# A change to a kernel

A Trainium2 kernel in raw Bass. Each change is traced through the code before it is run; then its result is given, and at the end why.

## The inputs

From the reference program:

~~~python
kernel_name = 'mk_flamingo_gated_d1_seqx_r4_35ea8f'
~~~

The reference program's inputs, by name, type and shape:

~~~text
x: float32 [2, 512, 1024]
ctx_4096: float32 [2, 1024, 1024]
g_xattn: float32 [1]
g_ffn: float32 [1]
L0_xattn_x1_scale: float32 [1]
L0_xattn_x1_zp: float32 [1]
L0_xattn_x2_scale: float32 [1]
L0_xattn_x2_zp: float32 [1]
L0_ffn_W: float32 [1024, 1024]
L0_ffn_b: float32 [1024]
L0_ffn_A: float32 [8, 16, 1024]
L0_ffn_B: float32 [8, 1024, 16]
L0_ffn_router_W: float32 [8, 1024]
L0_ffn_router_b: float32 [8]
~~~

## The kernel

This version passes the check below.

~~~python
from contextlib import ExitStack
import concourse.bass as bass
from concourse import mybir
P = 128
F32 = mybir.dt.float32
F32R = mybir.dt.float32r
F16 = mybir.dt.float16
U8 = mybir.dt.uint8
ALU = mybir.AluOpType
ACT = mybir.ActivationFunctionType
AX_X = mybir.AxisListType.X
LN_EPS = 1e-5
Q_MID = 128
Q_START = 34 + 144 + 1
LORA_SCALING = 2.0
S1, Z1, S2, Z2, GX, GF = range(6)
def gated_block(nc, x, ctx, scalars, w_t, a_t, b_t, bias, router_t, router_b, out):
    B, S, D = x.shape
    O = w_t.shape[1]
    ER = a_t.shape[1]
    E = router_t.shape[1]
    R = ER // E
    K = D // P
    TB = S // P
    T = B * TB
    NH = O // 512
    HB = K // NH
    Q_ROWS = S - 1 - Q_START
    XS = T - 1
    assert (P, ER, NH, TB, B) == (128, 128, 2, 4, 2) and D == O
    q_cols = [(max(Q_START - j * P, 0), min(S - 1 - j * P, P)) for j in range(TB)]
    q_tiles = [j for j in range(TB) if q_cols[j][1] > q_cols[j][0]]
    with ExitStack() as stack:
        def sb(name, shape, dt=F32):
            return stack.enter_context(nc.sbuf_tensor(name, shape, dt))
        def ps(name, shape, dt=F32):
            return stack.enter_context(nc.psum_tensor(name, shape, dt))
        def sem(name):
            return stack.enter_context(nc.semaphore(name))
        x_sb = sb("x_sb", [P, XS, D])
        raw = sb("raw", [P, 4, 1024])
        ctx_u8 = sb("ctx_u8", [P, 2, D], U8)
        ctx_q = sb("ctx_q", [P, K, D], F16)
        ctx_colsum = sb("ctx_colsum", [P, D], F16)
        xq_u8 = sb("xq_u8", [P, D], U8)
        xq_rows = sb("xq_rows", [P, D], F16)
        xq_t = sb("xq_t", [P, TB, K, P], F16)
        corr = sb("corr", [P, D])
        w_hi = sb("w_hi", [P, K, O], F32R)
        w_lo = sb("w_lo", [P, K, O], F32R)
        a_hi = sb("a_hi", [P, K, ER], F32R)
        a_lo = sb("a_lo", [P, K, ER], F32R)
        b_hi = sb("b_hi", [P, O], F32R)
        b_lo = sb("b_lo", [P, O], F32R)
        xhat = sb("xhat", [P, D])
        xt_hi = sb("xt_hi", [P, TB, K, P], F32R)
        xt_lo = sb("xt_lo", [P, TB, K, P], F32R)
        t_hi = sb("t_hi", [P, S], F32R)
        t_lo = sb("t_lo", [P, S], F32R)
        gbias = sb("gbias", [P, O])
        router_sb = sb("router_sb", [P, K, E])
        rb_sb = sb("rb_sb", [1, E])
        ident16 = sb("ident16", [P, P], F16)
        ident32 = sb("ident32", [P, P])
        ones16 = sb("ones16", [P, P], F16)
        one32 = sb("one32", [1, 1])
        neg_half = sb("neg_half", [P, 1])
        mid_neg = sb("mid_neg", [P, 1])
        par = sb("par", [P, 6])
        inv_s = sb("inv_s", [P, 2])
        inv_in = sb("inv_in", [P, 2])
        neg_inv = sb("neg_inv", [P, 1])
        th = sb("th", [P, 2])
        gain = sb("gain", [P, 4])
        gtmp = sb("gtmp", [P, 1])
        dz = sb("dz", [P, 2])
        stats = sb("stats", [P, 2 * T, NH, 6])
        mv = sb("mv", [P, 2 * T, 2])
        var_eps = sb("var_eps", [P, 2 * T])
        rstd = sb("rstd", [P, 2 * T])
        q_scale = sb("q_scale", [P, T])
        q_mean = sb("q_mean", [P, T])
        q_bias = sb("q_bias", [P, T])
        row_sum = sb("row_sum", [P, T])
        row_corr = sb("row_corr", [P, T])
        q_part = sb("q_part", [P, len(q_tiles), K])
        q_sum = sb("q_sum", [P, K])
        z_row = sb("z_row", [1, E])
        z_nmax = sb("z_nmax", [1, 1])
        z_exp = sb("z_exp", [1, E])
        z_tot = sb("z_tot", [1, 1])
        z_inv = sb("z_inv", [1, 1])
        route_row = sb("route_row", [1, ER])
        route = sb("route", [P, 1])
        acc = [[ps(f"acc{s}{n}", [P, 512]) for n in range(NH)] for s in range(2)]
        tr = [ps(f"tr{h}", [P, 512]) for h in range(2)]
        t_ps = ps("t_ps", [P, 512])
        misc = ps("misc", [P, 512])
        logits_ps = misc[0:1, 0:E]
        route_ps = misc[:, 64:65]
        x_in = [sem(f"x_in{t}") for t in range(T)]
        raw_in = [sem(f"raw_in{s}") for s in range(4)]
        par_in = sem("par_in")
        bias_in = sem("bias_in")
        router_in = sem("router_in")
        rb_in = sem("rb_in")
        out_done = sem("out_done")
        ident_set = sem("ident_set")
        consts_set = sem("consts_set")
        inv_ready = sem("inv_ready")
        th_ready = sem("th_ready")
        gsteps = sem("gsteps")
        stats_done = sem("stats_done")
        mv_done = sem("mv_done")
        var_ready = sem("var_ready")
        rstd_ready = sem("rstd_ready")
        coef_step = sem("coef_step")
        coef_ready = sem("coef_ready")
        xq_u8_ready = sem("xq_u8_ready")
        xq_rows_ready = sem("xq_rows_ready")
        xq_tr = sem("xq_tr")
        xq_t_ready = sem("xq_t_ready")
        ctx_u8_ready = sem("ctx_u8_ready")
        ctx_q_ready = sem("ctx_q_ready")
        colsum_done = sem("colsum_done")
        c_ps = sem("c_ps")
        corr_ready = sem("corr_ready")
        row_corr_ready = sem("row_corr_ready")
        x_corrected = sem("x_corrected")
        p1_done = sem("p1_done")
        x1_done = sem("x1_done")
        xhat_ready = sem("xhat_ready")
        xt_ps = sem("xt_ps")
        xt_hi_ready = sem("xt_hi_ready")
        xt_lo_ready = sem("xt_lo_ready")
        w_hi_ready = sem("w_hi_ready")
        w_lo_done = sem("w_lo_done")
        w_lo_dve = sem("w_lo_dve")
        gbias_ready = sem("gbias_ready")
        xb_ready = sem("xb_ready")
        tt_ps = sem("tt_ps")
        q_ready = sem("q_ready")
        logits_done = sem("logits_done")
        z_ready = sem("z_ready")
        nmax_ready = sem("nmax_ready")
        exp_ready = sem("exp_ready")
        z_inv_ready = sem("z_inv_ready")
        route_row_ready = sem("route_row_ready")
        route_done = sem("route_done")
        route_ready = sem("route_ready")
        t_hi_ready = sem("t_hi_ready")
        t_lo_ready = sem("t_lo_ready")
        p2_done = sem("p2_done")
        final_done = sem("final_done")
        halfk = K // 2
        w_view = w_t.rearrange("(k p) o -> p k o", p=P)
        a_view = a_t.rearrange("(k p) r -> p k r", p=P)
        a_pieces = [(a_view[:, h * halfk:(h + 1) * halfk, :], a_hi[:, h * halfk:(h + 1) * halfk, :],
                     a_lo[:, h * halfk:(h + 1) * halfk, :]) for h in range(2)]
        pieces = [(w_view[:, 2 * kk:2 * kk + 2, n * 512:(n + 1) * 512],
                   w_hi[:, 2 * kk:2 * kk + 2, n * 512:(n + 1) * 512],
                   w_lo[:, 2 * kk:2 * kk + 2, n * 512:(n + 1) * 512])
                  for n in range(NH) for kk in range(K // 2)]
        pieces += a_pieces
        pieces += [(b_t[:, n * 512:(n + 1) * 512], b_hi[:, n * 512:(n + 1) * 512],
                    b_lo[:, n * 512:(n + 1) * 512]) for n in range(NH)]
        NPIECES = len(pieces)
        W_HALF = K // 2
        W_PIECES = NH * W_HALF
        BY_DVE = (6,)
        def use_of_ctx(c):
            return c if c < K else c + NPIECES
        def use_of_piece(i):
            return K + i
        def raw_piece(i):
            u = use_of_piece(i) % 4
            src = pieces[i][0]
            if len(src.shape) == 3:
                m = src.shape[1]
                return raw[:, u, 0:m * src.shape[2]].rearrange("p (m n) -> p m n", m=m)
            return raw[:, u, 0:src.shape[1]]
        def wait_low(eng, i):
            eng.wait_ge(w_lo_done, len([m for m in range(i + 1) if m not in BY_DVE]))
            if [m for m in BY_DVE if m <= i]:
                eng.wait_ge(w_lo_dve, len([m for m in BY_DVE if m <= i]))
        block = stack.enter_context(nc.Block())
        @block.sync
        def _(sp):
            def load_x(t):
                sp.dma_start(x_sb[:, t % XS, :], x[t // TB, (t % TB) * P:(t % TB + 1) * P, :]).then_inc(x_in[t], 16)
            def load_ctx(c):
                u = use_of_ctx(c)
                if K > c >= 4:
                    sp.wait_ge(ctx_u8_ready, c - 3)
                if c >= K:
                    if c - K < 4:
                        wait_low(sp, NPIECES - 4 + c - K)
                    else:
                        sp.wait_ge(ctx_u8_ready, c - 3)
                sp.dma_start(raw[:, u % 4, :], ctx[c // K, (c % K) * P:(c % K + 1) * P, :]).then_inc(raw_in[u % 4], 16)
            def load_piece(i):
                if i < 4:
                    sp.wait_ge(ctx_u8_ready, K - 3 + i)
                else:
                    wait_low(sp, i - 4)
                sp.dma_start(raw_piece(i), pieces[i][0]).then_inc(raw_in[use_of_piece(i) % 4], 16)
            sp.dma_start(par[:, :], scalars.broadcast_to([P, 6])).then_inc(par_in, 16)
            load_x(0)
            load_ctx(0)
            load_x(1)
            for c in range(1, 5):
                load_ctx(c)
            load_x(2)
            for c in range(5, 7):
                load_ctx(c)
            load_x(3)
            load_ctx(7)
            for i in range(NPIECES):
                load_piece(i)
                if i == W_PIECES:
                    sp.dma_start(router_sb[:, :, :], router_t.rearrange("(k p) e -> p k e", p=P)).then_inc(router_in, 16)
                    sp.dma_start(rb_sb[:, :], router_b).then_inc(rb_in, 16)
                    sp.dma_start(gbias[:, :], bias.broadcast_to([P, O])).then_inc(bias_in, 16)
            for t in range(TB, XS):
                load_x(t)
            for c in range(K, B * K):
                load_ctx(c)
            def store(t):
                for n in range(NH):
                    sp.wait_ge(final_done, NH * t + n + 1)
                    sl = slice(n * 512, (n + 1) * 512)
                    sp.dma_start(out[t // TB, (t % TB) * P:(t % TB + 1) * P, sl],
                                 x_sb[:, t % XS, sl]).then_inc(out_done, 16)
            store(0)
            sp.wait_ge(out_done, 16 * NH)
            load_x(XS)
            for t in range(1, T):
                store(t)
            sp.wait_ge(out_done, 16 * NH * T)
        @block.gpsimd
        def _(pool):
            nc.gpsimd.memset(neg_half[:, :], -0.5).then_inc(consts_set, 1)
            nc.gpsimd.memset(mid_neg[:, :], -float(Q_MID)).then_inc(consts_set, 1)
            nc.gpsimd.memset(ident16[:, :], 0.0).then_inc(ident_set, 1)
            nc.gpsimd.memset(ident32[:, :], 0.0).then_inc(ident_set, 1)
            nc.gpsimd.memset(ones16[:, :], 1.0).then_inc(consts_set, 1)
            nc.gpsimd.memset(one32[:, :], 1.0).then_inc(consts_set, 1)
            pool.wait_ge(ident_set, 2)
            for m in (ident16, ident32):
                nc.gpsimd.affine_select(out=m[:, :], in_=m[:, :], compare_op=ALU.not_equal, fill=1.0, base=0,
                                        pattern=[[-1, P]], channel_multiplier=1).then_inc(ident_set, 1)
            pool.wait_ge(consts_set, 1)
            def rsqrt(i, n):
                pool.wait_ge(var_ready, n + 1)
                nc.gpsimd.tensor_tensor(rstd[:, i:i + 1], var_eps[:, i:i + 1], neg_half[:, :],
                                        ALU.pow).then_inc(rstd_ready, 1)
            def piece_low(i):
                u = use_of_piece(i)
                pool.wait_ge(w_hi_ready, i + 1)
                pool.wait_ge(raw_in[u % 4], 16 * (u // 4 + 1))
                nc.gpsimd.tensor_tensor(pieces[i][2], raw_piece(i), pieces[i][1].bitcast(F32),
                                        ALU.subtract).then_inc(w_lo_done, 1)
            def add_bias(t):
                pool.wait_ge(xhat_ready, t + 1)
                nc.gpsimd.tensor_tensor(x_sb[:, t % XS, :], x_sb[:, t % XS, :], gbias[:, :], ALU.add).then_inc(xb_ready, 1)
            for n in range(TB):
                rsqrt(n, n)
            piece_low(0)
            piece_low(1)
            rsqrt(T + 0, TB)
            piece_low(2)
            rsqrt(T + 1, TB + 1)
            piece_low(3)
            piece_low(4)
            rsqrt(T + 2, TB + 2)
            piece_low(5)
            piece_low(7)
            rsqrt(T + 3, TB + 3)
            rsqrt(TB, T)
            for i in range(W_PIECES, NPIECES):
                piece_low(i)
            pool.wait_ge(gbias_ready, 1)
            add_bias(0)
            for n in (1, 2):
                rsqrt(TB + n, T + n)
            add_bias(1)
            add_bias(2)
            rsqrt(TB + 3, T + 3)
            add_bias(3)
            for t in range(TB, T):
                rsqrt(T + t, T + t)
                add_bias(t)
        @block.scalar
        def _(act):
            def quantise_x(t):
                act.wait_ge(coef_ready, t + 1)
                act.wait_ge(x_in[t], 16)
                if t >= 1:
                    act.wait_ge(xq_rows_ready, t)
                nc.scalar.activation(xq_u8[:, :], x_sb[:, t % XS, :], ACT.Identity, bias=q_bias[:, t:t + 1],
                                     scale=q_scale[:, t:t + 1]).then_inc(xq_u8_ready, 1)
                act.wait_ge(xq_u8_ready, t + 1)
                if t >= 1:
                    act.wait_ge(xq_tr, t)
                nc.scalar.activation(xq_rows[:, :], xq_u8[:, :], ACT.Identity, bias=mid_neg[:, :],
                                     accum_out=row_sum[:, t:t + 1]).then_inc(xq_rows_ready, 1)
            def quantise_ctx(c):
                u = use_of_ctx(c)
                act.wait_ge(raw_in[u % 4], 16 * (u // 4 + 1))
                if c >= 2:
                    act.wait_ge(ctx_q_ready, c - 1)
                nc.scalar.activation(ctx_u8[:, c % 2, :], raw[:, u % 4, :], ACT.Identity, bias=par[:, Z2:Z2 + 1],
                                     scale=inv_s[:, 1:2]).then_inc(ctx_u8_ready, 1)
            def piece_high(i):
                u = use_of_piece(i)
                act.wait_ge(raw_in[u % 4], 16 * (u // 4 + 1))
                nc.scalar.activation(pieces[i][1], raw_piece(i), ACT.Copy).then_inc(w_hi_ready, 1)
            def xt_high(t):
                for h in range(2):
                    act.wait_ge(xt_ps, 2 * t + h + 1)
                    nc.scalar.activation(xt_hi[:, t % TB, h * HB:(h + 1) * HB, :],
                                         tr[h][:, :].rearrange("p (k r) -> p k r", r=P),
                                         ACT.Copy).then_inc(xt_hi_ready, 1)
            def correction(b):
                for n in range(NH):
                    act.wait_ge(c_ps, NH * b + n + 1)
                    if n == 0 and b:
                        act.wait_ge(x_corrected, TB * b)
                    nc.scalar.activation(corr[:, n * 512:(n + 1) * 512], (misc, t_ps)[n][:, :], ACT.Copy,
                                         scale=gain[:, 1:2]).then_inc(corr_ready, 1)
            def scaled_bias():
                act.wait_ge(bias_in, 16)
                act.wait_ge(th_ready, 1)
                nc.scalar.activation(gbias[:, :], gbias[:, :], ACT.Copy, scale=th[:, 1:2]).then_inc(gbias_ready, 1)
            def router_exp(b):
                act.wait_ge(nmax_ready, b + 1)
                nc.scalar.activation(z_exp[:, :], z_row[:, :], ACT.Exp, bias=z_nmax[:, :],
                                     accum_out=z_tot[:, :]).then_inc(exp_ready, 1)
            act.wait_ge(par_in, 16)
            nc.scalar.activation(th[:, :], par[:, GX:GF + 1], ACT.Tanh).then_inc(th_ready, 1)
            act.wait_ge(inv_ready, 1)
            act.wait_ge(consts_set, 2)
            quantise_ctx(0)
            quantise_x(0)
            quantise_ctx(1)
            quantise_x(1)
            for c in range(2, K):
                quantise_ctx(c)
            quantise_x(2)
            act.wait_ge(gsteps, 6)
            correction(0)
            quantise_x(3)
            for i in range(4):
                piece_high(i)
            xt_high(0)
            piece_high(4)
            piece_high(5)
            xt_high(1)
            piece_high(6)
            piece_high(7)
            xt_high(2)
            for i in range(W_PIECES, NPIECES):
                piece_high(i)
            xt_high(3)
            scaled_bias()
            quantise_x(4)
            quantise_ctx(K)
            quantise_ctx(K + 1)
            router_exp(0)
            for c in range(K + 2, K + 4):
                quantise_ctx(c)
            quantise_x(5)
            for c in range(K + 4, 2 * K):
                quantise_ctx(c)
            quantise_x(6)
            correction(1)
            quantise_x(7)
            for t in range(TB, T):
                xt_high(t)
            router_exp(1)
        @block.vector
        def _(dve):
            def statistics(i, t, n):
                for h in range(NH):
                    nc.vector.bn_stats(stats[:, i, h, :], x_sb[:, t % XS, h * 512:(h + 1) * 512]).then_inc(stats_done, 1)
                dve.wait_ge(stats_done, NH * (n + 1))
                nc.vector.bn_aggr(mv[:, i, :], stats[:, i, :, :].rearrange("p h s -> p (h s)")).then_inc(mv_done, 1)
                dve.wait_ge(mv_done, n + 1)
                nc.vector.tensor_scalar(var_eps[:, i:i + 1], mv[:, i, 1:2], LN_EPS, None,
                                        ALU.add).then_inc(var_ready, 1)
            def ln1_stats(t, n):
                dve.wait_ge(x_in[t], 16)
                statistics(t, t, n)
            def ln1_coef(t, n):
                dve.wait_ge(rstd_ready, n + 1)
                nc.vector.tensor_scalar(q_scale[:, t:t + 1], rstd[:, t:t + 1], inv_s[:, 0:1], None, ALU.mult)
                nc.vector.tensor_scalar(q_mean[:, t:t + 1], rstd[:, t:t + 1], mv[:, t, 0:1], neg_inv[:, :],
                                        ALU.mult, ALU.mult).then_inc(coef_step, 1)
                dve.wait_ge(coef_step, t + 1)
                nc.vector.tensor_scalar(q_bias[:, t:t + 1], q_mean[:, t:t + 1], par[:, Z1:Z1 + 1], None,
                                        ALU.add).then_inc(coef_ready, 1)
            def transposed_xq(t):
                dve.wait_ge(xq_tr, t + 1)
                nc.vector.tensor_copy(xq_t[:, t % TB, :, :],
                                      tr[t % 2][:, :].bitcast(F16).rearrange("p (k r) -> p k r", r=P)
                                      ).then_inc(xq_t_ready, 1)
            def centre_ctx(c):
                k, b = c % K, c // K
                dve.wait_ge(ctx_u8_ready, c + 1)
                if k == 0 and b:
                    dve.wait_ge(p1_done, TB * b)
                nc.vector.tensor_scalar(ctx_q[:, k, :], ctx_u8[:, c % 2, :], -float(Q_MID), None,
                                        ALU.add).then_inc(ctx_q_ready, 1)
            def sum_ctx(c):
                k, b = c % K, c // K
                if k == 0:
                    return
                assert b
                dve.wait_ge(ctx_q_ready, c + 1)
                if k == 1 and b:
                    dve.wait_ge(c_ps, NH * b)
                if k >= 2:
                    dve.wait_ge(colsum_done, k - 1)
                nc.vector.tensor_tensor(ctx_colsum[:, :], ctx_q[:, 0, :] if k == 1 else ctx_colsum[:, :],
                                        ctx_q[:, k, :], ALU.add).then_inc(colsum_done, 1)
            def correct_x(t):
                dve.wait_ge(xq_rows_ready, t + 1)
                nc.vector.tensor_scalar(row_corr[:, t:t + 1], row_sum[:, t:t + 1], gain[:, 2:3], gain[:, 3:4],
                                        ALU.mult, ALU.add).then_inc(row_corr_ready, 1)
                dve.wait_ge(row_corr_ready, t + 1)
                dve.wait_ge(corr_ready, NH * (t // TB + 1))
                nc.vector.scalar_tensor_tensor(out=x_sb[:, t % XS, :], in0=x_sb[:, t % XS, :], scalar=row_corr[:, t:t + 1],
                                               in1=corr[:, :], op0=ALU.add, op1=ALU.add).then_inc(x_corrected, 1)
            def attention_out(t):
                dve.wait_ge(x_corrected, t + 1)
                dve.wait_ge(p1_done, t + 1)
                for n in range(NH):
                    sl = x_sb[:, t % XS, n * 512:(n + 1) * 512]
                    nc.vector.scalar_tensor_tensor(out=sl, in0=acc[t % 2][n][:, :], scalar=gain[:, 0:1], in1=sl,
                                                   op0=ALU.mult, op1=ALU.add).then_inc(x1_done, 1)
            def ln2_stats(t, n):
                dve.wait_ge(x1_done, NH * (t + 1))
                statistics(T + t, t, n)
            def ln2_norm(t, n):
                dve.wait_ge(rstd_ready, n + 1)
                if t >= 1:
                    dve.wait_ge(xt_ps, 2 * t)
                nc.vector.tensor_scalar(xhat[:, :], x_sb[:, t % XS, :], mv[:, T + t, 0:1], rstd[:, T + t:T + t + 1],
                                        ALU.subtract, ALU.mult).then_inc(xhat_ready, 1)
            def xt_low(t):
                j = t % TB
                for h in range(2):
                    dve.wait_ge(xt_hi_ready, 2 * t + h + 1)
                    if j in q_tiles:
                        lo, hi = q_cols[j]
                        nc.vector.reduce_sum(q_part[:, q_tiles.index(j), h * HB:(h + 1) * HB],
                                             tr[h][:, :].rearrange("p (k r) -> p k r", r=P)[:, :, lo:hi], AX_X)
                    nc.vector.tensor_tensor(xt_lo[:, j, h * HB:(h + 1) * HB, :],
                                            tr[h][:, :].rearrange("p (k r) -> p k r", r=P),
                                            xt_hi[:, j, h * HB:(h + 1) * HB, :].bitcast(F32),
                                            ALU.subtract).then_inc(xt_lo_ready, 1)
            def query(b):
                dve.wait_ge(xt_lo_ready, 2 * TB * (b + 1))
                nc.vector.reduce_sum(q_sum[:, :], q_part[:, :, :].rearrange("p j k -> p k j"),
                                     AX_X).then_inc(q_ready, 1)
            def softmax(b):
                dve.wait_ge(logits_done, b + 1)
                if b == 0:
                    dve.wait_ge(rb_in, 16)
                nc.vector.scalar_tensor_tensor(out=z_row[:, :], in0=logits_ps, scalar=1.0 / Q_ROWS, in1=rb_sb[:, :],
                                               op0=ALU.mult, op1=ALU.add).then_inc(z_ready, 1)
                dve.wait_ge(z_ready, 2 * b + 1)
                nc.vector.reduce_max(z_nmax[:, :], z_row[:, :], AX_X).then_inc(z_ready, 1)
                dve.wait_ge(z_ready, 2 * b + 2)
                nc.vector.tensor_scalar(z_nmax[:, :], z_nmax[:, :], -1.0, None, ALU.mult).then_inc(nmax_ready, 1)
                dve.wait_ge(exp_ready, b + 1)
                nc.vector.reciprocal(z_inv[:, :], z_tot[:, :]).then_inc(z_inv_ready, 1)
                dve.wait_ge(z_inv_ready, b + 1)
                nc.vector.tensor_scalar(route_row[:, :].rearrange("p (e r) -> p e r", r=R),
                                        z_exp[:, :].unsqueeze(2).to_broadcast([1, E, R]),
                                        z_inv[:, :], LORA_SCALING, ALU.mult, ALU.mult).then_inc(route_row_ready, 1)
            def routed_t(b):
                dve.wait_ge(route_done, b + 1)
                nc.vector.tensor_copy(route[:, :], route_ps).then_inc(route_ready, 1)
                dve.wait_ge(route_ready, b + 1)
                dve.wait_ge(tt_ps, b + 1)
                nc.vector.tensor_scalar(t_hi[:, :], t_ps[:, :], route[:, :], None, ALU.mult).then_inc(t_hi_ready, 1)
                dve.wait_ge(t_hi_ready, b + 1)
                nc.vector.scalar_tensor_tensor(out=t_lo[:, :], in0=t_ps[:, :], scalar=route[:, :],
                                               in1=t_hi[:, :].bitcast(F32), op0=ALU.mult,
                                               op1=ALU.subtract).then_inc(t_lo_ready, 1)
            def final(t):
                dve.wait_ge(xb_ready, t + 1)
                for n in range(NH):
                    dve.wait_ge(p2_done, NH * t + n + 1)
                    sl = x_sb[:, t % XS, n * 512:(n + 1) * 512]
                    nc.vector.scalar_tensor_tensor(out=sl, in0=acc[t % 2][n][:, :], scalar=th[:, 1:2], in1=sl,
                                                   op0=ALU.mult, op1=ALU.add).then_inc(final_done, 1)
            def piece_low(i):
                u = use_of_piece(i)
                dve.wait_ge(w_hi_ready, i + 1)
                dve.wait_ge(raw_in[u % 4], 16 * (u // 4 + 1))
                nc.vector.tensor_tensor(pieces[i][2], raw_piece(i), pieces[i][1].bitcast(F32),
                                        ALU.subtract).then_inc(w_lo_dve, 1)
            dve.wait_ge(par_in, 16)
            nc.vector.tensor_copy(inv_in[:, :], par[:, 0:4:2]).then_inc(gsteps, 1)
            dve.wait_ge(gsteps, 1)
            nc.vector.reciprocal(inv_s[:, :], inv_in[:, :]).then_inc(inv_ready, 1)
            nc.vector.tensor_scalar(dz[:, :], par[:, 1:4:2], -1.0, float(Q_MID), ALU.mult, ALU.add).then_inc(gsteps, 1)
            dve.wait_ge(inv_ready, 1)
            nc.vector.tensor_scalar(neg_inv[:, :], inv_s[:, 0:1], -1.0, None, ALU.mult).then_inc(gsteps, 1)
            dve.wait_ge(gsteps, 3)
            ln1_stats(0, 0)
            ln1_coef(0, 0)
            ln1_stats(1, 1)
            ln1_coef(1, 1)
            dve.wait_ge(th_ready, 1)
            nc.vector.tensor_scalar(gain[:, 0:1], par[:, S1:S1 + 1], par[:, S2:S2 + 1], th[:, 0:1],
                                    ALU.mult, ALU.mult).then_inc(gsteps, 1)
            dve.wait_ge(gsteps, 4)
            nc.vector.tensor_scalar(gain[:, 1:3], dz[:, :], gain[:, 0:1], None, ALU.mult).then_inc(gsteps, 1)
            dve.wait_ge(gsteps, 5)
            nc.vector.tensor_scalar(gain[:, 3:4], gain[:, 1:2], dz[:, 1:2], float(D), ALU.mult,
                                    ALU.mult).then_inc(gsteps, 1)
            centre_ctx(0)
            transposed_xq(0)
            centre_ctx(1)
            centre_ctx(2)
            transposed_xq(1)
            ln1_stats(2, 2)
            centre_ctx(3)
            ln1_coef(2, 2)
            centre_ctx(4)
            centre_ctx(5)
            ln1_stats(3, 3)
            centre_ctx(6)
            ln1_coef(3, 3)
            centre_ctx(7)
            transposed_xq(2)
            correct_x(0)
            attention_out(0)
            ln2_stats(0, 4)
            transposed_xq(3)
            ln2_norm(0, 4)
            correct_x(1)
            xt_low(0)
            attention_out(1)
            ln2_stats(1, 5)
            correct_x(2)
            ln2_norm(1, 5)
            attention_out(2)
            xt_low(1)
            ln2_stats(2, 6)
            correct_x(3)
            ln2_norm(2, 6)
            piece_low(6)
            xt_low(2)
            attention_out(3)
            ln2_stats(3, 7)
            ln1_stats(4, 8)
            ln2_norm(3, 7)
            ln1_coef(4, 8)
            xt_low(3)
            query(0)
            centre_ctx(8)
            centre_ctx(9)
            sum_ctx(9)
            softmax(0)
            routed_t(0)
            final(0)
            ln1_stats(5, 9)
            ln1_coef(5, 9)
            ln1_stats(6, 10)
            ln1_coef(6, 10)
            final(1)
            for c in range(K + 2, K + 6):
                centre_ctx(c)
                sum_ctx(c)
            transposed_xq(4)
            ln1_stats(7, 11)
            ln1_coef(7, 11)
            final(2)
            for c in range(K + 6, K + 8):
                centre_ctx(c)
                sum_ctx(c)
            transposed_xq(5)
            correct_x(4)
            transposed_xq(6)
            correct_x(5)
            final(3)
            correct_x(6)
            transposed_xq(7)
            attention_out(4)
            ln2_stats(4, 12)
            correct_x(7)
            ln2_norm(4, 12)
            attention_out(5)
            xt_low(4)
            ln2_stats(5, 13)
            ln2_norm(5, 13)
            attention_out(6)
            ln2_stats(6, 14)
            xt_low(5)
            ln2_norm(6, 14)
            attention_out(7)
            ln2_stats(7, 15)
            xt_low(6)
            ln2_norm(7, 15)
            xt_low(7)
            query(1)
            softmax(1)
            routed_t(1)
            for t in range(TB, T):
                final(t)
        @block.tensor
        def _(pe):
            def transpose_xq(t):
                pe.wait_ge(xq_rows_ready, t + 1)
                if t >= 2:
                    pe.wait_ge(xq_t_ready, t - 1)
                if t >= TB:
                    pe.wait_ge(xt_lo_ready, 2 * TB)
                view = tr[t % 2][:, :].bitcast(F16)
                for k in range(K):
                    last = nc.tensor.transpose(view[:, k * P:(k + 1) * P], xq_rows[:, k * P:(k + 1) * P],
                                               ident16[:, :])
                last.then_inc(xq_tr, 1)
            def acc_free(t, second):
                j = t % TB
                if j >= 2:
                    if second:
                        pe.wait_ge(final_done, NH * (t - 1))
                    else:
                        pe.wait_ge(x1_done, NH * (t - 1))
                elif second:
                    pe.wait_ge(x1_done, NH * (t + 3))
                elif t >= TB:
                    pe.wait_ge(final_done, NH * (t - 1))
            def attend(tiles, with_sums=False):
                for t in tiles:
                    pe.wait_ge(xq_t_ready, t + 1)
                    acc_free(t, False)
                for k in range(K):
                    pe.wait_ge(ctx_q_ready, K * (tiles[0] // TB) + k + 1)
                    for t in tiles:
                        for n in range(NH):
                            last = nc.tensor.matmul(acc[t % 2][n][:, :], xq_t[:, t % TB, k, :],
                                                    ctx_q[:, k, n * 512:(n + 1) * 512],
                                                    start=(k == 0), stop=(k == K - 1))
                        if k == K - 1:
                            last.then_inc(p1_done, 1)
                    if with_sums:
                        for n in range(NH):
                            last = nc.tensor.matmul((misc, t_ps)[n][:, :], ones16[:, :],
                                                    ctx_q[:, k, n * 512:(n + 1) * 512],
                                                    start=(k == 0), stop=(k == K - 1))
                            if k == K - 1:
                                last.then_inc(c_ps, 1)
            def column_sums():
                pe.wait_ge(colsum_done, K - 1)
                pe.wait_ge(t_lo_ready, 1)
                for n in range(NH):
                    nc.tensor.matmul((misc, t_ps)[n][:, :], ones16[:, :], ctx_colsum[:, n * 512:(n + 1) * 512],
                                     start=True, stop=True).then_inc(c_ps, 1)
            def transpose_xhat(t):
                pe.wait_ge(xhat_ready, t + 1)
                pe.wait_ge(xq_t_ready, TB * (t // TB + 1))
                for h in range(2):
                    if t >= 1:
                        pe.wait_ge(xt_lo_ready, 2 * (t - 1) + h + 1)
                    for i in range(HB):
                        k = h * HB + i
                        last = nc.tensor.transpose(tr[h][:, i * P:(i + 1) * P], xhat[:, k * P:(k + 1) * P],
                                                   ident32[:, :])
                    last.then_inc(xt_ps, 1)
            def split_product(dst, lhs_hi, lhs_lo, rhs_hi, rhs_lo, first, last):
                nc.tensor.matmul(dst, lhs_hi, rhs_hi, start=first, stop=False)
                nc.tensor.matmul(dst, lhs_hi, rhs_lo, start=False, stop=False)
                return nc.tensor.matmul(dst, lhs_lo, rhs_hi, start=False, stop=last)
            def base(t, n, ks):
                if n == 0 and ks[0] == 0:
                    pe.wait_ge(xt_lo_ready, 2 * (t + 1))
                    acc_free(t, True)
                for k in ks:
                    if t == 0 and k % 2 == 0:
                        wait_low(pe, n * W_HALF + k // 2)
                    split_product(acc[t % 2][n][:, :], xt_hi[:, t % TB, k, :], xt_lo[:, t % TB, k, :],
                                  w_hi[:, k, n * 512:(n + 1) * 512], w_lo[:, k, n * 512:(n + 1) * 512],
                                  k == 0, False)
            def lora_down(b):
                pe.wait_ge(xt_lo_ready, 2 * TB * (b + 1))
                wait_low(pe, W_PIECES + 1)
                pe.wait_ge(corr_ready, NH * (b + 1))
                for k in range(K):
                    last = split_product(t_ps[:, :].rearrange("p (j r) -> p j r", r=P),
                                         a_hi[:, k, :], a_lo[:, k, :],
                                         xt_hi[:, :, k, :], xt_lo[:, :, k, :], k == 0, k == K - 1)
                last.then_inc(tt_ps, 1)
            def router(b):
                pe.wait_ge(q_ready, b + 1)
                pe.wait_ge(corr_ready, NH * (b + 1))
                if b == 0:
                    pe.wait_ge(router_in, 16)
                for k in range(K):
                    last = nc.tensor.matmul(logits_ps, q_sum[:, k:k + 1], router_sb[:, k, :],
                                            start=(k == 0), stop=(k == K - 1))
                last.then_inc(logits_done, 1)
            def route_column(b):
                pe.wait_ge(route_row_ready, b + 1)
                nc.tensor.matmul(route_ps, route_row[:, :], one32[:, :], start=True, stop=True).then_inc(route_done, 1)
            def lora_up(t, n):
                j = t % TB
                pe.wait_ge(t_lo_ready, t // TB + 1)
                if t == 0:
                    wait_low(pe, NPIECES - 1)
                split_product(acc[t % 2][n][:, :], t_hi[:, j * P:(j + 1) * P], t_lo[:, j * P:(j + 1) * P],
                              b_hi[:, n * 512:(n + 1) * 512], b_lo[:, n * 512:(n + 1) * 512],
                              False, True).then_inc(p2_done, 1)
            ALLK = list(range(K))
            pe.wait_ge(consts_set, 4)
            pe.wait_ge(ident_set, 4)
            for b in range(B):
                t = b * TB
                if b == 0:
                    transpose_xq(0)
                    transpose_xq(1)
                    attend([0, 1], with_sums=True)
                    transpose_xq(2)
                    transpose_xq(3)
                else:
                    attend([t])
                    attend([t + 1])
                attend([t + 2])
                transpose_xhat(t)
                attend([t + 3])
                base(t, 0, ALLK)
                transpose_xhat(t + 1)
                base(t, 1, ALLK)
                transpose_xhat(t + 2)
                base(t + 1, 0, ALLK)
                transpose_xhat(t + 3)
                lora_down(b)
                router(b)
                base(t + 1, 1, ALLK[:2])
                route_column(b)
                base(t + 1, 1, ALLK[2:6])
                lora_up(t, 0)
                lora_up(t, 1)
                base(t + 1, 1, ALLK[6:])
                lora_up(t + 1, 0)
                lora_up(t + 1, 1)
                for j in (2, 3):
                    for n in range(NH):
                        base(t + j, n, ALLK)
                        lora_up(t + j, n)
                        if b == 0 and n == 0:
                            transpose_xq(2 + j)
                        if b == 0 and j == 3:
                            if n == 0:
                                column_sums()
                                transpose_xq(6)
                            else:
                                transpose_xq(7)
_IN = ["x", "ctx", "scalars", "w_t", "a_t", "b_t", "bias", "router_t", "router_b"]
def kernel(x, ctx_4096, g_xattn, g_ffn, L0_xattn_x1_scale, L0_xattn_x1_zp, L0_xattn_x2_scale, L0_xattn_x2_zp,
           L0_ffn_W, L0_ffn_b, L0_ffn_A, L0_ffn_B, L0_ffn_router_W, L0_ffn_router_b):
    import numpy as np
    import concourse.bacc as bacc
    from concourse.bass_utils import run_bass_kernel_spmd
    x, ctx_4096, W, A, Bm = (np.asarray(v) for v in (x, ctx_4096, L0_ffn_W, L0_ffn_A, L0_ffn_B))
    O, D = W.shape
    E, R, _ = A.shape
    arrays = {
        "x": x,
        "ctx": ctx_4096,
        "scalars": np.concatenate([np.asarray(v).reshape(1, 1) for v in (
            L0_xattn_x1_scale, L0_xattn_x1_zp, L0_xattn_x2_scale, L0_xattn_x2_zp, g_xattn, g_ffn)], axis=1),
        "w_t": np.ascontiguousarray(W.T),
        "a_t": np.ascontiguousarray(A.reshape(E * R, D).T),
        "b_t": np.ascontiguousarray(Bm.transpose(0, 2, 1).reshape(E * R, O)),
        "bias": np.asarray(L0_ffn_b).reshape(1, O),
        "router_t": np.ascontiguousarray(np.asarray(L0_ffn_router_W).T),
        "router_b": np.asarray(L0_ffn_router_b).reshape(1, E),
    }
    nc = bacc.Bacc("TRN2", target_bir_lowering=False, num_devices=1)
    f32 = mybir.dt.float32
    args = [nc.dram_tensor(n, arrays[n].shape, f32, kind="ExternalInput").ap() for n in _IN]
    out = nc.dram_tensor("out", x.shape, f32, kind="ExternalOutput").ap()
    gated_block(nc, *args, out)
    r = run_bass_kernel_spmd(nc, [arrays], core_ids=[0])
    return r.results[0]["out"]
~~~

## The check

Each version is built for the chip and then run in the instruction-level simulator with its race detector on. The run must end, and the outputs must be finite and agree with the reference within bounds. A version can fail by a data race, a semaphore race, a deadlock, NaN or inf, wrong values, a read of memory that it has not written, or a refusal by the build. The simulator fills memory that was never written with NaN and refuses most reads of bytes that still belong to an earlier tile. The race detector takes semaphore waits and drains, with what follows from them, as order. Queue order serves between TensorE's matmuls and transposes, except in the row-tile case below; on another engine it does not order a compute instruction's write after an earlier compute instruction's read, whatever the distance. It also counts as data races, when nothing orders them, two engines on one PSUM bank and 32-partition quadrant, reads included; two matmuls from different row tiles of one tiling mode into one bank and quadrant; and two Pool instructions in which different Q7 cores both read or both write the same 16 partitions, the cores being counted from each operand's start partition. A wait on an engine's compute instruction covers its earlier compute instructions. Most reads of SBUF or PSUM bytes last written under another tensor's name are refused, padding included.

## Change 1, to the kernel above

~~~diff
--- before.py
+++ after.py
@@ -266,14 +266,14 @@
             for n in range(TB):
                 rsqrt(n, n)
             piece_low(0)
+            rsqrt(T + 0, TB)
             piece_low(1)
-            rsqrt(T + 0, TB)
             piece_low(2)
             rsqrt(T + 1, TB + 1)
             piece_low(3)
             piece_low(4)
+            piece_low(5)
             rsqrt(T + 2, TB + 2)
-            piece_low(5)
             piece_low(7)
             rsqrt(T + 3, TB + 3)
             rsqrt(TB, T)
@@ -342,15 +342,15 @@
             act.wait_ge(consts_set, 2)
             quantise_ctx(0)
             quantise_x(0)
-            quantise_ctx(1)
             quantise_x(1)
-            for c in range(2, K):
+            for c in range(1, K):
                 quantise_ctx(c)
             quantise_x(2)
             act.wait_ge(gsteps, 6)
             correction(0)
+            piece_high(0)
             quantise_x(3)
-            for i in range(4):
+            for i in range(1, 4):
                 piece_high(i)
             xt_high(0)
             piece_high(4)
@@ -415,12 +415,11 @@
                 k, b = c % K, c // K
                 if k == 0:
                     return
-                assert b
                 dve.wait_ge(ctx_q_ready, c + 1)
                 if k == 1 and b:
                     dve.wait_ge(c_ps, NH * b)
                 if k >= 2:
-                    dve.wait_ge(colsum_done, k - 1)
+                    dve.wait_ge(colsum_done, (K - 1) * b + k - 1)
                 nc.vector.tensor_tensor(ctx_colsum[:, :], ctx_q[:, 0, :] if k == 1 else ctx_colsum[:, :],
                                         ctx_q[:, k, :], ALU.add).then_inc(colsum_done, 1)
             def correct_x(t):
@@ -524,18 +523,25 @@
                                     ALU.mult).then_inc(gsteps, 1)
             centre_ctx(0)
             transposed_xq(0)
+            transposed_xq(1)
             centre_ctx(1)
+            sum_ctx(1)
             centre_ctx(2)
-            transposed_xq(1)
+            sum_ctx(2)
             ln1_stats(2, 2)
             centre_ctx(3)
             ln1_coef(2, 2)
+            sum_ctx(3)
             centre_ctx(4)
+            sum_ctx(4)
             centre_ctx(5)
+            sum_ctx(5)
             ln1_stats(3, 3)
             centre_ctx(6)
             ln1_coef(3, 3)
+            sum_ctx(6)
             centre_ctx(7)
+            sum_ctx(7)
             transposed_xq(2)
             correct_x(0)
             attention_out(0)
@@ -636,7 +642,7 @@
                     pe.wait_ge(x1_done, NH * (t + 3))
                 elif t >= TB:
                     pe.wait_ge(final_done, NH * (t - 1))
-            def attend(tiles, with_sums=False):
+            def attend(tiles, at_half=None):
                 for t in tiles:
                     pe.wait_ge(xq_t_ready, t + 1)
                     acc_free(t, False)
@@ -649,16 +655,12 @@
                                                     start=(k == 0), stop=(k == K - 1))
                         if k == K - 1:
                             last.then_inc(p1_done, 1)
-                    if with_sums:
-                        for n in range(NH):
-                            last = nc.tensor.matmul((misc, t_ps)[n][:, :], ones16[:, :],
-                                                    ctx_q[:, k, n * 512:(n + 1) * 512],
-                                                    start=(k == 0), stop=(k == K - 1))
-                            if k == K - 1:
-                                last.then_inc(c_ps, 1)
-            def column_sums():
-                pe.wait_ge(colsum_done, K - 1)
-                pe.wait_ge(t_lo_ready, 1)
+                    if at_half and k == K - 3:
+                        at_half()
+            def column_sums(b):
+                pe.wait_ge(colsum_done, (K - 1) * (b + 1))
+                if b:
+                    pe.wait_ge(t_lo_ready, b)
                 for n in range(NH):
                     nc.tensor.matmul((misc, t_ps)[n][:, :], ones16[:, :], ctx_colsum[:, n * 512:(n + 1) * 512],
                                      start=True, stop=True).then_inc(c_ps, 1)
@@ -724,8 +726,8 @@
                 if b == 0:
                     transpose_xq(0)
                     transpose_xq(1)
-                    attend([0, 1], with_sums=True)
-                    transpose_xq(2)
+                    attend([0, 1], at_half=lambda: transpose_xq(2))
+                    column_sums(0)
                     transpose_xq(3)
                 else:
                     attend([t])
@@ -734,19 +736,21 @@
                 transpose_xhat(t)
                 attend([t + 3])
                 base(t, 0, ALLK)
+                base(t, 1, ALLK[:4])
                 transpose_xhat(t + 1)
-                base(t, 1, ALLK)
+                base(t, 1, ALLK[4:])
+                base(t + 1, 0, ALLK[:4])
                 transpose_xhat(t + 2)
-                base(t + 1, 0, ALLK)
+                base(t + 1, 0, ALLK[4:])
+                base(t + 1, 1, ALLK[:1])
                 transpose_xhat(t + 3)
+                base(t + 1, 1, ALLK[1:3])
+                router(b)
                 lora_down(b)
-                router(b)
-                base(t + 1, 1, ALLK[:2])
                 route_column(b)
-                base(t + 1, 1, ALLK[2:6])
+                base(t + 1, 1, ALLK[3:])
                 lora_up(t, 0)
                 lora_up(t, 1)
-                base(t + 1, 1, ALLK[6:])
                 lora_up(t + 1, 0)
                 lora_up(t + 1, 1)
                 for j in (2, 3):
@@ -757,7 +761,7 @@
                             transpose_xq(2 + j)
                         if b == 0 and j == 3:
                             if n == 0:
-                                column_sums()
+                                column_sums(1)
                                 transpose_xq(6)
                             else:
                                 transpose_xq(7)
~~~

### Trace

1. The diff, hunk by hunk.
 - Pool: `rsqrt(T + 0, TB)` moves before `piece_low(1)`, and `piece_low(5)` before `rsqrt(T + 2, TB + 2)`. Touches rstd, w_lo, `rstd_ready`, `w_lo_done`.
 - ACT: `quantise_x(1)` moves before `quantise_ctx(1)`, and `piece_high(0)` before `quantise_x(3)`.
 - DVE `sum_ctx`: the assert goes, and the wait becomes `(K - 1) * b + k - 1`.
 - DVE main list: `transposed_xq(1)` moves earlier, and `sum_ctx(1..7)` are added for batch 0. Touches ctx_colsum.
 - PE `attend`: `with_sums` is replaced by `at_half`, which is called at k == 5. `column_sums(b)` now serves both batches, in misc and t_ps.
 - PE main list, batch 0 start: `transpose_xq(2)` sits inside attend, and `column_sums(0)` follows.
 - PE main list, second product: the `base` calls are split around `transpose_xhat(t+1..t+3)`, and `router` goes before `lora_down`.
 - The last hunk makes the call `column_sums(1)`.

2. Pool and ACT at the start. ACT runs `quantise_ctx(0)`, `quantise_x(0)`, `quantise_x(1)`. The last needs `coef_ready` 2, `xq_rows_ready` 1 and `xq_tr` 1. DVE gives coef 2 before `centre_ctx(0)`, and PE's `transpose_xq(0)` gives `xq_tr` 1. DVE's `transposed_xq(1)` needs `xq_tr` 2, which PE issues before any attend. `quantise_ctx(2)` needs `ctx_q_ready` 1, given by `centre_ctx(0)`. This start runs.

3. Batch 0 column sums. `sum_ctx(1)` waits `ctx_q_ready` 2 and writes ctx_colsum from ctx_q[0] and ctx_q[1], so nothing unwritten is read. `sum_ctx(2)` waits `colsum_done` 1, and `sum_ctx(7)` waits 6. In batch 1, c = 9 has k = 1 and waits `c_ps` 2, which covers PE's read in `column_sums(0)`. For c = 10 the wait is 7 + 1 = 8, the count after `sum_ctx(9)`. The values are integers of size at most 128 each, and eight of them sum to at most 1024, exact in fp16.

4. Attend with the hook. At k = 5, `transpose_xq(2)` waits `xq_rows_ready` 3 and `xq_t_ready` 1. ACT reaches `quantise_x(2)` after `quantise_ctx(7)`, which needs `ctx_q_ready` 6. DVE's `centre_ctx(5)` waits on no PE product for b = 0. `coef_ready` 3 needs rstd 3, from Pool's first four rsqrt calls. The hook writes tr[0], a different bank from acc, so the open groups keep their bits. After k = 7, `column_sums(0)` waits `colsum_done` 7, from DVE's `sum_ctx(7)`. DVE at that point has waited only on ACT, Pool and `xq_tr` 2. Then `transpose_xq(3)` waits `xq_rows_ready` 4. ACT's `correction(0)` has `c_ps` 2, and `piece_high(0)` has its load, gated by `ctx_u8_ready` 5. No cycle here.

5. Pool order against the first `base` split. `base(0, 1, ALLK[:4])` waits for pieces 4 and 5 before `transpose_xhat(1)`. Would Pool be stuck on `rsqrt(T + 2)` first? `piece_low(5)` now precedes it. `piece_low(3)` follows `rsqrt(T + 1)`, which needs `var_ready` 6 from `ln2_stats(1, 5)`. DVE gets there after `xt_low(0)` and `attention_out(1)`, served by `transpose_xhat(0)` and p1 2. `piece_high(5)` comes after only `xt_high(0)`. So `w_lo_done` reaches 6 and `transpose_xhat(1)` runs.

6. The next PE lines: `base(t, 1, ALLK[4:])` needs pieces 6 and 7. Piece 6 is DVE's, after `ln2_norm(2, 6)`. That needs rstd 7 from Pool's `rsqrt(T + 2)`, which needs `var_ready` 7 from `ln2_stats(2, 6)` after `xt_low(1)`, and this has xt_ps 4. `piece_high(6)` and `piece_high(7)` follow `xt_high(1)`. `attend([3])` finished before `base(0, 0)`. These are met, so base(0, 1) completes.

7. Then comes the added `base(t+1, 0, ALLK[:4])`, placed before `transpose_xhat(t + 2)`. With n == 0 and ks[0] == 0 it runs `pe.wait_ge(xt_lo_ready, 2 * (t + 1))`, that is 4, satisfied by `xt_low(1)`. It then runs `acc_free(1, True)`. Here j = 1 is below 2 and `second` is true, so the branch is `pe.wait_ge(x1_done, NH * (t + 3))` = 2 · 4 = 8.

8. Who brings `x1_done` to 8? Each `attention_out` adds 2, so tiles 0, 1 and 2 give 6, and `attention_out(3)` gives 8. The DVE order is unchanged by the diff: `piece_low(6)`, `xt_low(2)`, `attention_out(3)`. `xt_low(2)` first waits `xt_hi_ready` 2·2 + 0 + 1 = 5. ACT's `xt_high(2)` gives that only after `act.wait_ge(xt_ps, 5)`. `xt_ps` stands at 4 after `transpose_xhat(1)`, and the fifth increment comes from `transpose_xhat(2)`, queued on PE behind the stalled base.

9. Is there any other source? `x1_done` is incremented only in `attention_out`, `xt_ps` only in `transpose_xhat`, and `xt_hi_ready` only in `xt_high`. The earlier PE order had `transpose_xhat(t + 2)` ahead of `base(t + 1, 0, ...)`, which opened this loop. Now PE waits for DVE, DVE for ACT, and ACT for PE. The cycle is closed on every schedule. The corresponding wait for t = 0 is 6, met by `attention_out(2)`, which precedes `xt_low(1)`, so the first half is not affected.

10. The remaining places. `router(b)` before `lora_down(b)` puts logits in misc, whose column sums ACT has read by `corr_ready`; `router` waits for that itself. `column_sums(1)` waits `colsum_done` 14 and `t_lo_ready` 1. None of these is reached in batch 0.

11. Could a race be met first? The new DVE writes to ctx_colsum are chained by `colsum_done`. PE reads them after 7. tr[0] is rewritten by `transpose_xq(2)` after `xq_t_ready` 1. Both misc and t_ps are first written by `column_sums(0)`, and ACT reads them after `c_ps`. The certain fault is the cycle of steps 7 and 8. The forecast is that the run stops with PE waiting for `x1_done` 8 at 6, DVE for `xt_hi_ready` 5 at 4, and ACT for `xt_ps` 5 at 4.

Verdict before the run: it deadlocks (chance of passing: 2 in 100).

### Result

The version deadlocked.

~~~text
DeadlockException: Deadlock detected!
simulate(): machine quiescent with 43 timeline(s) still parked — deadlock:
  core 0 I-102: parked on SemWait { wait: SyncWait { sync_type: semaphore, id: 146, ant_name: Some("w_lo_done"), wait_mode: sem_ge_imm, wait_value: Some(8), wait_reg: None }, receive_overhead_ns: 0 }
  core 0 I-1135: parked on SemWait { wait: SyncWait { sync_type: semaphore, id: 140, ant_name: Some("x1_done"), wait_mode: sem_ge_imm, wait_value: Some(8), wait_reg: None }, receive_overhead_ns: 29 }
  core 0 I-208: parked on SemWait { wait: SyncWait { sync_type: semaphore, id: 124, ant_name: Some("var_ready"), wait_mode: sem_ge_imm, wait_value: Some(8), wait_reg: None }, receive_overhead_ns: 35 }
~~~

## Trying a fix

Steps 7 and 8 found the cycle. I-1135's `x1_done` 8 is PE's added `base(t + 1, 0, ALLK[:4])`. `var_ready` 8 is Pool's `rsqrt(T + 3, TB + 3)` behind DVE, and `w_lo_done` 8 is `load_ctx(8)` behind Pool. `attention_out(3)` must precede `xt_low(2)`, as batch 1 already orders its pair.

~~~diff
--- before.py
+++ after.py
@@ -561,6 +561,6 @@
             ln2_norm(2, 6)
             piece_low(6)
+            attention_out(3)
             xt_low(2)
-            attention_out(3)
             ln2_stats(3, 7)
             ln1_stats(4, 8)
~~~

`attention_out(3)` needs `x_corrected` 4 and `p1_done` 4, both available before `base(0, 0)` finishes, so `x1_done` reaches 8 without `transpose_xhat(2)`. It reads acc[1] while PE writes acc[0], and the later acc[1] write waits for 8. Batch 1 reaches 16 before `xt_low(6)`. The remaining risk is a second fault in the unreached router, LoRA or batch 1 column sums; their waits trace clean, including the reuse of misc and ctx_colsum. Chance of passing: 91 in 100.

The patched version passed the check.

The pass confirms the cure, for this version in the simulator, not on a chip. Nothing of the change is given up; `xt_low(2)` only queues behind `attention_out(3)`. The cause's "must precede" is too strong: `transpose_xhat(t + 2)` before `base(t + 1, 0, ALLK[:4])` would also open the cycle (not run). The forecast's "both available before `base(0, 0)` finishes" is false: `correct_x(3)` follows `xt_low(1)`, which needs `transpose_xhat(1)`, queued after that base.

## Why change 1 failed

The rule comes from the code: each queue stalls at an unmet wait, so a wait may not need work queued behind it. Before the change, `transpose_xhat(t + 2)` stood ahead of `base(t + 1, 0, ALLK)`, so the same DVE order was harmless. A chip would hang too, since the Trainium skill's page "Debugging Trainium Hangs" lists unsatisfiable semaphore waits as a cause.

The trace in hindsight. The forecast of the trace was right. Steps 7 and 8 decided it.

Step 4 is false in "DVE at that point has waited only on ACT, Pool and `xq_tr` 2". `ln1_stats` also waits `x_in[t]` for tiles 0 to 3, and DVE opens with `par_in`; both come from SP loads. Those loads need `ctx_u8_ready` at most 3, for `load_x(3)` behind `load_ctx(6)`, so the step's conclusion of no cycle stands.

The failing run left the later `router`, `lora_down` and `column_sums(1)` order untested. The patched version ran through it and passed.

To carry over. When accumulating work for a later tile is moved ahead of a transpose on the same queue, work out the bank-free wait it brings along, and check that the engine which meets that wait does not first need the transpose now queued behind it.
